# A change to a kernel

A Trainium2 kernel in raw Bass. Each change is traced through the code before it is run; then its result is given, and at the end why.

## The inputs

From the reference program:

~~~python
kernel_name = 'mk_seq_postln_d1_jaxref_r4_6ea101'
~~~

The reference program's inputs, by name, type and shape:

~~~text
L0_attn_u: float32 [1, 4096, 512]
L0_attn_W_in: float32 [512, 2320]
L0_attn_conv_w: float32 [4, 1280]
L0_attn_conv_b: float32 [1280]
L0_attn_dt_bias: float32 [16]
L0_attn_A_log: float32 [16]
L0_attn_D: float32 [16]
L0_attn_norm_scale: float32 [1024]
L0_attn_W_out: float32 [1024, 512]
L0_ffn_W_up: float32 [2048, 512]
L0_ffn_b_up: float32 [2048]
L0_ffn_W_down: float32 [256, 2048]
L0_ffn_b_down: float32 [256]
L0_ffn_W_q: float32 [1024, 256]
L0_ffn_keys: float32 [8, 64, 2, 64]
L0_ffn_down_embed: float32 [4096, 256]
L0_ffn_up_embed: float32 [4096, 512]
~~~

## The kernel

This version passes the check below. Parts that the changes do not touch are left out, as marked.

~~~python
from contextlib import ExitStack
import numpy as np
import concourse.bass as bass
from concourse import mybir
F32 = mybir.dt.float32
U32 = mybir.dt.uint32
ALU = mybir.AluOpType
ACT = mybir.ActivationFunctionType
AX = mybir.AxisListType
P = 128
T = 4096
D = 512
DI = 1024
NS = 128
NH = 16
HD = 64
TAPS = 4
CONV = DI + 2 * NS
DPROJ = 2 * DI + 2 * NS + NH
DC = 2048
DP = 256
EH = 8
TOP = 8
NK = 64
# ... lines 25 to 27 left out
NT = T // P
KD = D // P
KC = CONV // P
KX = DI // P
KU = DC // P
KP = DP // P
RING = 13
PICKS = EH * TOP
NG = 2 * EH
DTB = 8
# ... lines 38 to 44 stand in the diff
          dt_bias, A_log, D_cols, norm_cols, b_up, b_down, out):
    with ExitStack() as ctx:
        def sb(name, shape, dt=F32):
            return ctx.enter_context(nc.sbuf_tensor(name, shape, dt))
        def sem(name):
            return ctx.enter_context(nc.semaphore(name))
        w_in = sb("w_in", [P, KD, DPROJ])
        w_out = sb("w_out", [P, KX, D])
        w_up = sb("w_up", [P, KD, DC])
        w_down = sb("w_down", [P, KU, DP])
        w_key = sb("w_key", [P, KP, NG * NK])
        cst = sb("cst", [P, 4, P])
        ident, later, upto, ones = (cst[:, n, :] for n in range(4))
# ... lines 58 to 62 left out
        ncol = sb("ncol", [P, KX])
        bup = sb("bup", [P, KU])
        bdown = sb("bdown", [P, DP])
        small = sb("small", [P, 3, NH])
        steps = sb("steps", [P, NT, NH])
# ... lines 68 to 73 stand in the diff
        cur = sb("cur", [P, 2, NH])
        decay = sb("decay", [P, 2, NH])
        seg = sb("seg", [P, NH, P])
        bcb = sb("bcb", [P, 2, P])
        xdt = sb("xdt", [P, DI])
        xdec = sb("xdec", [P, DI])
        state = sb("state", [P, DI])
        x1 = sb("x1", [P, D])
        st6 = sb("st6", [P, 6])
        mv = sb("mv", [P, 2])
        sm = sb("sm", [P, 8])
        v1 = sb("v1", [P, NG, TOP])
        i1 = sb("i1", [P, NG, TOP], U32)
        v2 = sb("v2", [P, EH, TOP])
# ... lines 88 to 92 left out
        prob = sb("prob", [P, EH, TOP])
        psm = sb("psm", [P, 2, EH])
        hcur = sb("hcur", [P, DP])
        acc = sb("acc", [P, 2, D])
# ... lines 97 to 103 left out
        uT_v = ut[:, :].rearrange("p (k c) -> p k c", k=KD)
        btok, cbm = bcb[:, 0, :], bcb[:, 1, :]
# ... lines 106 to 121 stand in the diff
        key_stage = stage[0:HALF, NG * DP:WQ_END].rearrange("p (g c) -> p g c", g=NG)
        u_stage = [stage[:, a:a + DTB * D].rearrange("p (t k c) -> p t k c", t=DTB, k=KD) for a in (WQ_END, 0)]
# ... lines 124 to 126 left out
        ublk_in, ut_in, utok_in = [sem("ublk_in0"), sem("ublk_in1")], sem("ut_in"), sem("utok_in")
        row_in = [sem(f"row_in{n}") for n in range(RING)]
        out_done = sem("out_done")
        zeroed, const_made, expa_made = sem("zeroed"), sem("const_made"), sem("expa_made")
        keyw_mm, keyw_out = sem("keyw_mm"), sem("keyw_out")
        dt_mm, dt_raw, dt_act, dt_dve = sem("dt_mm"), sem("dt_raw"), sem("dt_act"), sem("dt_dve")
        xbc_mm, z_mm, seg_mm, xT_mm, cb_mm, yoff_mm, y_mm, st_mm = (
            sem(n) for n in ("xbc_mm", "z_mm", "seg_mm", "xT_mm", "cb_mm", "yoff_mm", "y_mm", "st_mm"))
        yT_mm, op_mm, x1T_mm, h1_mm, hp_mm, hT_mm, sim_mm, row_pe = (
            sem(n) for n in ("yT_mm", "op_mm", "x1T_mm", "h1_mm", "hp_mm", "hT_mm", "sim_mm", "row_pe"))
        hist_ok, raw_ok, tap_ok, xc_ok, z_ok, am_ok, e_ok, dec_ok = (
            sem(n) for n in ("hist_ok", "raw_ok", "tap_ok", "xc_ok", "z_ok", "am_ok", "e_ok", "dec_ok"))
        yT_ok, sq_ok, rms_ok, ln_ok, x1T_ok, h1_ok, hT_ok, exp_ok, hcur_ok, coef_ok, diag_ok, ln2_ok = (
            sem(n) for n in ("yT_ok", "sq_ok", "rms_ok", "ln_ok", "x1T_ok", "h1_ok", "hT_ok", "exp_ok", "hcur_ok",
                             "coef_ok", "diag_ok", "ln2_ok"))
        cur_ok, conv_ok, cbm_ok, xdt_ok, g_ok, xdec_ok, yoff_ok, y_half, y_ok, dcy_ok, st_ok, rr_ok, bn_ok, x1_ok, h_ok = (
            sem(n) for n in ("cur_ok", "conv_ok", "cbm_ok", "xdt_ok", "g_ok", "xdec_ok", "yoff_ok", "y_half", "y_ok",
                             "dcy_ok", "st_ok", "rr_ok", "bn_ok", "x1_ok", "h_ok"))
        top1_ok, top2_ok, hot_ok, pick_ok, ixy_ok, idx_ok, soft_ok, dot_ok, zp_ok, row_used, sum_ok, r2_ok, o_ok = (
            sem(n) for n in ("top1_ok", "top2_ok", "hot_ok", "pick_ok", "ixy_ok", "idx_ok", "soft_ok", "dot_ok",
# ... lines 147 to 150 left out
        def _(sp):
# ... lines 152 to 154 left out
            sp.dma_start(wq_stage, W_q.rearrange("(g n) c -> n g c", n=HALF)).then_inc(wq_in, 16)
            sp.dma_start(key_stage, keysT).then_inc(wq_in, 16)
            load_u_block(0)
            sp.wait_ge(keyw_mm, 4)
            load_u_block(1)
            for b in range(2, NT // DTB):
# ... lines 161 to 175 stand in the diff
                sp.dma_start(out[bass.ds(t, 1)].rearrange("t p c -> p (t c)"), obuf).then_inc(out_done, 16)
            load_u(1)
            with sp.Fori(2, NT) as i:
                load_u(i)
                store(i - 2)
                sp.sem_inc(sp_fence, 1)
            store(NT - 2)
            store(NT - 1)
            sp.wait_ge(out_done, 16 * NT + 16)
        @block.gpsimd
        def _(pool):
            pool.memset(epsc[:, :], EPS).then_inc(zeroed, 1)
# ... lines 188 to 210 stand in the diff
            for c in range(KP):
                for b in range(2):
                    for g in range(8):
                        gg = b * 8 + g
                        m = pe.matmul(bank[2 * c + b][:, g * NK:(g + 1) * NK], wq_stage[:, gg, c * P:(c + 1) * P],
# ... lines 216 to 227 left out
            pe.wait_ge(dt_raw, NT // DTB)
            pe.wait_ge(w_in_in, 16)
# ... lines 230 to 262 stand in the diff
                        n = PE_ROWS.index(k)
                        pe.wait_ge(diag_ok, len(PE_ROWS) * t + n + 1)
                        pe.matmul(bank[SUM][:, :], diag_c[:, n % DIAGS, :], ring[:, k % RING, DP:ROW],
                                  start=(n == 0), stop=(n == len(PE_ROWS) - 1)).then_inc(row_pe, 1)
            def tile(i, first, back, ahead):
# ... lines 268 to 299 stand in the diff
                    for hh in (2 * c, 2 * c + 1):
                        m = pe.matmul(at[:, col + hh % 2 * HD:col + hh % 2 * HD + HD], seg[:, hh, :],
                                      xdt[:, hh * HD:(hh + 1) * HD], start=False,
                                      stop=(c % 4 == 3 and hh % 2 == 1), skip_group_check=True)
                    if c % 4 == 3:
                        m.then_inc(y_mm, 1)
# ... lines 306 to 317 stand in the diff
                    pe.wait_ge(const_made, 2 * KX)
# ... lines 319 to 374 stand in the diff
            tile(NT - 1, False, True, False)
            for s in range(EH):
                weighted(NT - 1, s)
        @block.scalar
        def _(act):
            w_in_k = W_in.rearrange("(k p) n -> p k n", p=P)
            act.dma_start(w_in[:, :, DPROJ - NH:DPROJ], w_in_k[:, :, DPROJ - NH:DPROJ]).then_inc(wdt_in, 16)
# ... lines 382 to 390 left out
            act.dma_start(bdown[:, :], b_down).then_inc(w_small, 16)
# ... lines 392 to 404 left out
            def coefs(t, s):
                act.wait_ge(zp_ok, EH * t + s + 1)
                act.activation(coef[:, s * TOP:(s + 1) * TOP], zp[:, s * TOP:(s + 1) * TOP], ACT.Silu)\
                    .then_inc(coef_ok, 1)
                act.wait_ge(coef_ok, EH * t + s + 1)
                for k in PE_ROWS:
                    if k // TOP == s:
                        n = PE_ROWS.index(k)
                        if n >= DIAGS:
                            act.wait_ge(row_pe, len(PE_ROWS) * t + n - DIAGS + 1)
                        act.activation(diag_c[:, n % DIAGS, :], ident, ACT.Copy, scale=coef[:, k:k + 1])\
                            .then_inc(diag_ok, 1)
            def inputs(i, first):
                if not first:
                    act.wait_ge(conv_ok, KC * 3 * i)
                    act.activation(raw[:, :, 0:TAPS - 1], raw[:, :, P:P + TAPS - 1], ACT.Copy).then_inc(hist_ok, 1)
                    act.wait_ge(hist_ok, i)
# ... lines 422 to 433 stand in the diff
                for hh in range(NH):
                    m = act.activation(seg[:, hh, :], upto, ACT.Copy, scale=cur[:, 1, hh:hh + 1])
# ... lines 436 to 470 stand in the diff
                act.wait_ge(bn_ok, 4 * i + 3)
# ... lines 472 to 478 stand in the diff
                    act.activation(h1T[:, c, :], bank[UP_BANKS[b]][:, (c % 4) * P:(c % 4 + 1) * P], ACT.Silu,
# ... lines 480 to 486 stand in the diff
            def back_sqrt(t):
                act.wait_ge(sum_ok, 4 * t + 4)
                act.activation(smb[:, 0:1], mvb[:, 1:2], ACT.Sqrt, bias=epsc[:, :]).then_inc(ln2_ok, 1)
            def hand_over(i, first):
# ... lines 491 to 526 stand in the diff
            tile(NT - 1, False, True, False)
            for s in range(EH):
                coefs(NT - 1, s)
            back_sqrt(NT - 1)
        @block.vector
        def _(dve):
            for c in range(2 * KP):
                dve.wait_ge(keyw_mm, c + 1)
                dve.tensor_copy(w_key[:, c // 2, (c % 2) * BANK:(c % 2 + 1) * BANK], bank[c][:, :]).then_inc(keyw_out, 1)
            dve.wait_ge(w_small, 160)
            for c in range(KX):
                dve.tensor_scalar(diag_d[:, c, :], ident, dcol[:, c:c + 1], None, ALU.mult).then_inc(const_made, 1)
# ... lines 539 to 569 left out
            dve.wait_ge(zeroed, 3)
            def heads(ap):
                return ap.rearrange("p (n c) -> p n c", c=HD)
            def time_steps(i):
                dt_i = steps[:, bass.ds(i, 1), :]
                dve.tensor_scalar(cur[:, 0:1, :], dt_i, 1.0, None, ALU.mult).then_inc(cur_ok, 1)
                dve.scalar_tensor_tensor(out=cur[:, 1:2, :], in0=dt_i, scalar=-1.0, in1=small[:, 2:3, :],
                                         op0=ALU.mult, op1=ALU.mult).then_inc(cur_ok, 1)
            def convolve(i):
                for j in range(TAPS - 1):
                    for c in range(KC):
                        if j == 0:
                            dve.wait_ge(tap_ok, KC * i + c + 1)
                        else:
                            dve.wait_ge(conv_ok, KC * (3 * i + j - 1) + c + 1)
# ... lines 585 to 595 stand in the diff
                dve.tensor_tensor(cbm, cbm, upto, ALU.mult).then_inc(cbm_ok, 1)
                dve.wait_ge(xdt_ok, 2 * i + 2)
                dve.wait_ge(e_ok, 4 * i + 4)
                dve.tensor_tensor(heads(xdec[:, :]), heads(xdt[:, :]),
                                  seg[:, :, P - 1:P].to_broadcast([P, NH, HD]), ALU.mult).then_inc(xdec_ok, 1)
                dve.wait_ge(cbm_ok, i + 1)
                dve.wait_ge(xdec_ok, i + 1)
                dve.tensor_tensor(seg[:, :, :], seg[:, :, :], cbm.unsqueeze(1).to_broadcast([P, NH, P]),
                                  ALU.mult).then_inc(g_ok, 1)
            def scan_out(i):
                dve.wait_ge(yoff_mm, 2 * i + 2)
                dve.tensor_tensor(heads(state[:, :]), heads(state[:, :]),
# ... lines 608 to 619 stand in the diff
                    dve.wait_ge(y_half, 2 * i + b + 1)
                    dve.tensor_tensor(y[:, b * BANK:(b + 1) * BANK], y[:, b * BANK:(b + 1) * BANK],
                                      zs[:, b * BANK:(b + 1) * BANK], ALU.mult).then_inc(y_ok, 1)
                dve.wait_ge(dcy_ok, i + 1)
# ... lines 624 to 637 stand in the diff
                dve.wait_ge(bn_ok, 4 * i + 2)
                dve.sem_inc(dve_fence, 1)
                dve.bn_aggr(mv[:, :], st6[:, :]).then_inc(bn_ok, 1)
            def norm1(i):
                dve.wait_ge(ln_ok, i + 1)
                dve.reciprocal(sm[:, 4:5], sm[:, 3:4]).then_inc(bn_ok, 1)
                dve.wait_ge(bn_ok, 4 * i + 4)
# ... lines 645 to 666 stand in the diff
                    m = dve.max(out=v2[:, n, :], in_=allsc[:, n, :])
                m.then_inc(top2_ok, 1)
                dve.wait_ge(top2_ok, 4 * i + 1)
                dve.sem_inc(dve_fence, 1)
# ... lines 671 to 678 stand in the diff
                dve.tensor_scalar(bk[:, :], pk_v, TOP - 1, None, ALU.bitwise_and).then_inc(top2_ok, 1)
                hot_x = allsc.rearrange("p n (k a) -> p n k a", a=TOP)
                hot_y = hot.rearrange("p (n k) a -> p n k a", n=EH)
                for n, (place, one) in enumerate(((ak, hot_x), (bk, hot_y))):
                    dve.wait_ge(top2_ok, 4 * i + 3 + n)
                    dve.tensor_tensor(one.rearrange("p n k a -> p (n k) a"),
                                      place[:, :].unsqueeze(2).to_broadcast([P, PICKS, TOP]),
                                      iota[:, :].unsqueeze(1).to_broadcast([P, PICKS, TOP]),
                                      ALU.is_equal).then_inc(hot_ok, 1)
                for n, one in enumerate((hot_x, hot_y)):
                    dve.wait_ge(hot_ok, 2 * i + n + 1)
                    dve.tensor_tensor(one, one, i1[:, n * EH:(n + 1) * EH, :].unsqueeze(2).to_broadcast([P, EH, TOP, TOP]),
                                      ALU.mult).then_inc(pick_ok, 1)
                for n, one in enumerate((hot_x, hot_y)):
# ... lines 693 to 700 stand in the diff
                dve.wait_ge(soft_ok, 4 * i + 2)
                dve.reciprocal(psm[:, 1, :], psm[:, 0, :]).then_inc(soft_ok, 1)
# ... lines 703 to 714 stand in the diff
                dve.wait_ge(dot_ok, PICKS * t + (s + 1) * TOP)
                if s == 0:
# ... lines 717 to 722 stand in the diff
                        continue
# ... lines 724 to 729 stand in the diff
                    else:
                        dve.scalar_tensor_tensor(out=acc[:, n % 2, :], in0=ring[:, k % RING, DP:ROW],
                                                 scalar=coef[:, k:k + 1], in1=x1[:, :] if n == 0 else acc[:, n % 2, :],
                                                 op0=ALU.mult, op1=ALU.add).then_inc(row_used, 1)
            def back_stats(t):
                dve.wait_ge(row_used, len(DVE_ROWS) * (t + 1))
                dve.tensor_tensor(acc[:, 0, :], acc[:, 0, :], acc[:, 1, :], ALU.add).then_inc(sum_ok, 1)
                dve.wait_ge(sum_ok, 4 * t + 1)
                dve.wait_ge(row_pe, len(PE_ROWS) * (t + 1))
                dve.tensor_tensor(acc[:, 0, :], acc[:, 0, :], bank[SUM][:, :], ALU.add).then_inc(sum_ok, 1)
                dve.wait_ge(sum_ok, 4 * t + 2)
                dve.bn_stats(st6b[:, :], acc[:, 0, :]).then_inc(sum_ok, 1)
# ... lines 742 to 744 left out
            def back_norm(t):
                dve.wait_ge(ln2_ok, t + 1)
                dve.reciprocal(smb[:, 1:2], smb[:, 0:1]).then_inc(r2_ok, 1)
                dve.wait_ge(r2_ok, t + 1)
# ... lines 749 to 781 stand in the diff
            for c in range(KX):
                dve.tensor_scalar(w_out[:, c, :], w_out[:, c, :], ncol[:, c:c + 1], None, ALU.mult)\
                    .then_inc(const_made, 1)
            tile(0, True, False, True)
            with dve.Fori(1, NT - 1) as i:
                tile(i, False, True, True)
            tile(NT - 1, False, True, False)
# ... lines 789 to 795 stand in the diff
           L0_ffn_W_q, L0_ffn_keys, L0_ffn_down_embed, L0_ffn_up_embed):
    import concourse.bacc as bacc
# ... lines 798 to 837 left out
~~~

## The check

Each version is built for the chip and then run in the instruction-level simulator with its race detector on. The run must end, and the outputs must be finite and agree with the reference within bounds. A version can fail by a data race, a semaphore race, a deadlock, NaN or inf, wrong values, a read of memory that it has not written, or a refusal by the build. The simulator fills memory that was never written with NaN and refuses most reads of bytes that still belong to an earlier tile.

## Change 1, to the kernel above

~~~diff
--- before.py
+++ after.py
@@ -38,7 +38,7 @@
 EPS = 1e-5
 BANK = 512
 ON_PE = (2, 5)
-DIAGS = 4
+DIAGS = 3
 PE_ROWS = [k for k in range(PICKS) if k % TOP in ON_PE]
 DVE_ROWS = [k for k in range(PICKS) if k % TOP not in ON_PE]
 def build(nc, uT, u, W_in, W_out, W_upT, W_downT, W_q, keysT, embed, consts, iota8, conv_w, conv_b,
@@ -68,6 +68,7 @@
         epsc = sb("epsc", [P, 1])
         ring = sb("ring", [P, RING, ROW])
         ut = sb("ut", [P, D])
+        h = sb("h", [P, DP])
         raw = sb("raw", [P, KC, TAPS - 1 + P])
         xc = sb("xc", [P, KC, P])
         zs = sb("zs", [P, DI])
@@ -106,16 +107,16 @@
         y = xdt
         yT = xdec
         h1T = seg
+        u_tok = zs[:, D:DI]
         x1T = zs[:, 0:D].rearrange("p (k c) -> p k c", k=KD)
-        h = zs[:, D:D + DP]
         hT = zs[:, D + DP:DI].rearrange("p (k c) -> p k c", k=KP)
         allsc = xdt[:, 0:BANK].rearrange("p (n c) -> p n c", n=EH)
         hot = xdt[:, BANK:DI].rearrange("p (k c) -> p k c", k=PICKS)
-        obuf = xdt[:, BANK:DI]
+        obuf = acc[:, 1, :]
         bank = [ctx.enter_context(nc.psum_tensor(f"bank{n}", [P, BANK], F32)) for n in range(8)]
-        SUM = 5
-        SEG_BANKS = (6, 0, 1, 2)
-        UP_BANKS = (6, 7, 0, 3)
+        Z_BANKS, SEG_BANKS, XT_BANKS, MISC, YOFF_BANKS = (0, 2), (4, 1, 3, 0), (1, 3), 2, (4, 0)
+        Y_BANKS, ST_BANKS, YT_BANKS, OP, XBC_BANKS = (6, 7), (1, 3), (2, 4), 0, (6, 7, 1)
+        X1T, UP_BANKS, DOWN, HT, SIM_BANKS, SUM = 3, (2, 4, 0, 6), 7, 1, (6, 7), 5
         stage = ring[:, :, :].rearrange("p a b -> p (a b)")
         WQ_END = NG * DP + NG * NK
         wq_stage = stage[0:HALF, 0:NG * DP].rearrange("p (g c) -> p g c", g=NG)
@@ -161,15 +162,15 @@
                 sp.wait_ge(dt_mm, b - 1)
                 load_u_block(b)
             sp.dma_start(ut[:, :], uT[0]).then_inc(ut_in, 16)
-            sp.wait_ge(z_mm, 2)
-            sp.dma_start(ut[:, :], u[0]).then_inc(utok_in, 16)
+            sp.wait_ge(y_ok, 2)
+            sp.dma_start(u_tok, u[0]).then_inc(utok_in, 16)
             def load_u(i):
-                sp.wait_ge(bn_ok, 4 * i - 3)
+                sp.wait_ge(z_mm, 2 * i)
                 sp.sem_inc(sp_fence, 1)
                 sp.dma_start(ut[:, :], uT[bass.ds(i, 1)].rearrange("t p c -> p (t c)")).then_inc(ut_in, 16)
-                sp.wait_ge(z_mm, 2 * i + 2)
+                sp.wait_ge(y_ok, 2 * i + 2)
                 sp.sem_inc(sp_fence, 1)
-                sp.dma_start(ut[:, :], u[bass.ds(i, 1)].rearrange("t p c -> p (t c)")).then_inc(utok_in, 16)
+                sp.dma_start(u_tok, u[bass.ds(i, 1)].rearrange("t p c -> p (t c)")).then_inc(utok_in, 16)
             def store(t):
                 sp.wait_ge(o_ok, t + 1)
                 sp.sem_inc(sp_fence, 1)
@@ -188,23 +189,24 @@
             pool.memset(smb[:, :], 0.0).then_inc(out_done, 16)
             pool.memset(state[:, :], 0.0).then_inc(zeroed, 1)
             pool.memset(raw[:, :, 0:TAPS - 1], 0.0).then_inc(zeroed, 1)
-            def gathers(t):
+            def gathers(t, first):
                 pool.wait_ge(idx_ok, t + 1)
                 pool.sem_inc(pool_fence, 1)
                 for k in range(PICKS):
-                    if k >= RING:
-                        if k - RING in PE_ROWS:
-                            pool.wait_ge(row_pe, len(PE_ROWS) * t + PE_ROWS.index(k - RING) + 1)
+                    j, of = (k - RING, t) if k >= RING else (max(range(k, PICKS, RING)), t - 1)
+                    if k >= RING or not first:
+                        if j in PE_ROWS:
+                            pool.wait_ge(row_pe, len(PE_ROWS) * of + PE_ROWS.index(j) + 1)
                         else:
-                            pool.wait_ge(row_used, len(DVE_ROWS) * t + DVE_ROWS.index(k - RING) + 1)
+                            pool.wait_ge(row_used, len(DVE_ROWS) * of + DVE_ROWS.index(j) + 1)
                         pool.sem_inc(pool_fence, 1)
                     pool.indirect_dma_start(
                         out=ring[:, k % RING, :], out_offset=None, in_=embed,
                         in_offset=bass.IndirectOffsetOnAxis(ap=idx[:, k:k + 1], axis=0))\
                         .then_inc(row_in[k % RING], 16)
-            gathers(0)
+            gathers(0, True)
             with pool.Fori(1, NT) as t:
-                gathers(t)
+                gathers(t, False)
         @block.tensor
         def _(pe):
             pe.wait_ge(wq_in, 32)
@@ -230,33 +232,52 @@
             def xbc_proj(i, first):
                 pe.wait_ge(ut_in, 16 * i + 16)
                 if not first:
-                    pe.wait_ge(h1_ok, KU * i)
-                    pe.wait_ge(h_ok, i)
-                    pe.wait_ge(x1T_ok, i)
+                    pe.wait_ge(y_ok, 2 * i)
+                    pe.wait_ge(st_ok, 2 * i - 1)
                 for c in range(KC):
                     for k in range(KD):
-                        m = pe.matmul(bank[c // 4][:, (c % 4) * P:(c % 4 + 1) * P],
+                        m = pe.matmul(bank[XBC_BANKS[c // 4]][:, (c % 4) * P:(c % 4 + 1) * P],
                                       w_in[:, k, DI + c * P:DI + (c + 1) * P], uT_v[:, k, :],
                                       start=(k == 0), stop=(k == KD - 1))
                     if c in (3, 7, KC - 1):
                         m.then_inc(xbc_mm, 1)
-            def z_proj(i, first):
-                if not first:
-                    pe.wait_ge(hT_ok, i)
+            def lead(i, first, share):
                 for b in range(2):
                     for k in range(KD):
-                        m = pe.matmul(bank[3 + b][:, :], uT_v[:, k, :], w_in[:, k, b * BANK:(b + 1) * BANK],
+                        m = pe.matmul(bank[Z_BANKS[b]][:, :], uT_v[:, k, :], w_in[:, k, b * BANK:(b + 1) * BANK],
                                       start=(k == 0), stop=(k == KD - 1))
                     m.then_inc(z_mm, 1)
-            def segments(i, first):
-                if not first:
-                    pe.wait_ge(top1_ok, 3 * i)
+                    if b == 0:
+                        share(6)
+                pe.wait_ge(tap_ok, KC * (i + 1))
                 for b, at in enumerate(SEG_BANKS):
                     pe.wait_ge(am_ok, 4 * i + b + 1)
-                    if at < 3:
-                        pe.wait_ge(tap_ok, KC * i + min(4 * at + 4, KC))
+                    if b == 3:
+                        pe.wait_ge(z_ok, 2 * i + 1)
                     pe.matmul(bank[at][:, :], later, seg[:, 4 * b:4 * b + 4, :],
                               start=True, stop=True).then_inc(seg_mm, 1)
+                pe.wait_ge(xc_ok, i + 1)
+                for c in range(KX):
+                    if c % 4 == 0:
+                        pe.wait_ge(e_ok, 4 * i + 2 + c // 4)
+                    m = pe.transpose(bank[XT_BANKS[c // 4]][:, (c % 4) * P:(c % 4 + 1) * P], xc[:, c, :], ident)
+                    if c % 4 == 3:
+                        m.then_inc(xT_mm, 1)
+                pe.wait_ge(z_ok, 2 * i + 2)
+                pe.transpose(bank[MISC][:, 0:P], xc[:, KX, :], ident)
+                pe.matmul(bank[MISC][:, P:2 * P], xc[:, KX, :], xc[:, KX + 1, :], start=True, stop=True)
+                pe.matmul(bank[MISC][:, 2 * P:2 * P + NH], upto, cur[:, 1, :], start=True, stop=True)
+                pe.matmul(bank[MISC][:, 3 * P:3 * P + NH], ones, cur[:, 1, :], start=True, stop=True)\
+                    .then_inc(cb_mm, 1)
+                if first:
+                    pe.wait_ge(zeroed, 3)
+                else:
+                    pe.wait_ge(st_ok, 2 * i)
+                pe.wait_ge(e_ok, 4 * i + 4)
+                for b in range(2):
+                    pe.matmul(bank[YOFF_BANKS[b]][:, :], xc[:, KX + 1, :], state[:, b * BANK:(b + 1) * BANK],
+                              start=True, stop=True).then_inc(yoff_mm, 1)
+                share(7)
             def weighted(t, s):
                 for k in PE_ROWS:
                     if k // TOP == s:
@@ -268,32 +289,14 @@
                 def share(s):
                     if back:
                         weighted(i - 1, s)
-                pe.wait_ge(xc_ok, i + 1)
-                pe.wait_ge(z_ok, 2 * i + 2)
-                for c in range(KX):
-                    m = pe.transpose(bank[(7, 4)[c // 4]][:, (c % 4) * P:(c % 4 + 1) * P], xc[:, c, :], ident)
-                    if c % 4 == 3:
-                        m.then_inc(xT_mm, 1)
-                pe.transpose(bank[3][:, 0:P], xc[:, KX, :], ident)
-                pe.matmul(bank[3][:, P:2 * P], xc[:, KX, :], xc[:, KX + 1, :], start=True, stop=True)
-                pe.matmul(bank[3][:, 2 * P:2 * P + NH], upto, cur[:, 1, :], start=True, stop=True)
-                pe.matmul(bank[3][:, 3 * P:3 * P + NH], ones, cur[:, 1, :], start=True, stop=True)\
-                    .then_inc(cb_mm, 1)
-                if first:
-                    pe.wait_ge(zeroed, 3)
-                else:
-                    pe.wait_ge(st_ok, 2 * i)
-                pe.wait_ge(e_ok, 4 * i + 3)
-                for b in range(2):
-                    pe.matmul(bank[b][:, :], xc[:, KX + 1, :], state[:, b * BANK:(b + 1) * BANK],
-                              start=True, stop=True).then_inc(yoff_mm, 1)
-                share(0)
                 if first:
                     pe.wait_ge(const_made, KX)
+                else:
+                    pe.wait_ge(top1_ok, 3 * i)
                 pe.wait_ge(xdt_ok, 2 * i + 2)
                 pe.wait_ge(g_ok, i + 1)
                 for c in range(KX):
-                    at = bank[(6, 2)[c // 4]]
+                    at = bank[Y_BANKS[c // 4]]
                     col = (c % 4) * P
                     pe.matmul(at[:, col:col + P], xc[:, c, :], diag_d[:, c, :], start=(c % 4 == 0), stop=False,
                               skip_group_check=True)
@@ -306,12 +309,13 @@
                 pe.wait_ge(xdec_ok, i + 1)
                 pe.wait_ge(dec_ok, 3 * i + 3)
                 for b in range(2):
-                    pe.matmul(bank[(7, 4)[b]][:, :], btok, xdec[:, b * BANK:(b + 1) * BANK],
+                    pe.matmul(bank[ST_BANKS[b]][:, :], btok, xdec[:, b * BANK:(b + 1) * BANK],
                               start=True, stop=True).then_inc(st_mm, 1)
-                share(1)
+                share(0)
                 pe.wait_ge(y_ok, 2 * i + 2)
                 for c in range(KX):
-                    m = pe.transpose(bank[(3, 0)[c // 4]][:, (c % 4) * P:(c % 4 + 1) * P], y[:, c * P:(c + 1) * P], ident)
+                    m = pe.transpose(bank[YT_BANKS[c // 4]][:, (c % 4) * P:(c % 4 + 1) * P], y[:, c * P:(c + 1) * P],
+                                     ident)
                     if c % 4 == 3:
                         m.then_inc(yT_mm, 1)
                 if first:
@@ -319,56 +323,63 @@
                 for c in range(KX):
                     if c % 4 == 0:
                         pe.wait_ge(yT_ok, 2 * i + c // 4 + 1)
-                    m = pe.matmul(bank[1][:, :], yT[:, c * P:(c + 1) * P], w_out[:, c, :],
+                    m = pe.matmul(bank[OP][:, :], yT[:, c * P:(c + 1) * P], w_out[:, c, :],
                                   start=(c == 0), stop=(c == KX - 1))
                 m.then_inc(op_mm, 1)
+                share(1)
+                if ahead:
+                    xbc_proj(i + 1, False)
                 share(2)
                 pe.wait_ge(x1_ok, i + 1)
+                pe.wait_ge(st_ok, 2 * i + 2)
                 for k in range(KD):
-                    m = pe.transpose(bank[2][:, k * P:(k + 1) * P], x1[:, k * P:(k + 1) * P], ident)
+                    m = pe.transpose(bank[X1T][:, k * P:(k + 1) * P], x1[:, k * P:(k + 1) * P], ident)
                 m.then_inc(x1T_mm, 1)
-                share(3)
                 if first:
                     pe.wait_ge(w_up_in, 16)
                 pe.wait_ge(x1T_ok, i + 1)
-                pe.wait_ge(st_ok, 2 * i + 2)
                 for c in range(KU):
+                    if c == 12 and ahead:
+                        pe.wait_ge(tap_ok, KC * (i + 1) + 4)
                     for k in range(KD):
                         m = pe.matmul(bank[UP_BANKS[c // 4]][:, (c % 4) * P:(c % 4 + 1) * P],
                                       w_up[:, k, c * P:(c + 1) * P], x1T[:, k, :], start=(k == 0), stop=(k == KD - 1))
                     if c % 4 == 3:
                         m.then_inc(h1_mm, 1)
-                    if c == 7:
+                    if c == 3:
+                        share(3)
+                    if c == 11:
                         share(4)
                 if first:
                     pe.wait_ge(w_down_in, 16)
+                if ahead:
+                    pe.wait_ge(tap_ok, KC * (i + 1) + 8)
                 for c in range(KU):
                     if c % 4 == 0:
                         pe.wait_ge(h1_ok, KU * i + c + 4)
-                    m = pe.matmul(bank[1][:, 0:DP], h1T[:, c, :], w_down[:, c, :],
+                    m = pe.matmul(bank[DOWN][:, 0:DP], h1T[:, c, :], w_down[:, c, :],
                                   start=(c == 0), stop=(c == KU - 1))
                 m.then_inc(hp_mm, 1)
                 share(5)
                 pe.wait_ge(h_ok, i + 1)
+                if ahead:
+                    pe.wait_ge(tap_ok, KC * (i + 2))
                 for c in range(KP):
-                    m = pe.transpose(bank[4][:, c * P:(c + 1) * P], h[:, c * P:(c + 1) * P], ident)
+                    m = pe.transpose(bank[HT][:, c * P:(c + 1) * P], h[:, c * P:(c + 1) * P], ident)
                 m.then_inc(hT_mm, 1)
                 pe.wait_ge(hT_ok, i + 1)
                 for b in range(2):
                     for c in range(KP):
-                        m = pe.matmul(bank[6 + b][:, :], hT[:, c, :], w_key[:, c, b * BANK:(b + 1) * BANK],
+                        m = pe.matmul(bank[SIM_BANKS[b]][:, :], hT[:, c, :], w_key[:, c, b * BANK:(b + 1) * BANK],
                                       start=(c == 0), stop=(c == KP - 1))
                 m.then_inc(sim_mm, 1)
-                share(6)
                 if ahead:
-                    xbc_proj(i + 1, False)
-                share(7)
-                if ahead:
-                    z_proj(i + 1, False)
-                    segments(i + 1, False)
+                    lead(i + 1, False, share)
+                else:
+                    share(6)
+                    share(7)
             xbc_proj(0, True)
-            z_proj(0, True)
-            segments(0, True)
+            lead(0, True, lambda s: None)
             tile(0, True, False, True)
             with pe.Fori(1, NT - 1) as i:
                 tile(i, False, True, True)
@@ -422,12 +433,17 @@
                     act.wait_ge(y_mm, 2 * i)
                 for b in range(3):
                     n = min(4, KC - 4 * b)
+                    at = bank[XBC_BANKS[b]]
                     act.wait_ge(xbc_mm, 3 * i + b + 1)
                     act.activation(raw[:, 4 * b:4 * b + n, TAPS - 1:],
-                                   bank[b][:, 0:n * P].rearrange("p (a c) -> p a c", a=n), ACT.Copy).then_inc(raw_ok, 1)
+                                   at[:, 0:n * P].rearrange("p (a c) -> p a c", a=n), ACT.Copy).then_inc(raw_ok, 1)
                     for c in range(4 * b, 4 * b + n):
-                        act.activation(xc[:, c, :], bank[b][:, (c % 4) * P:(c % 4 + 1) * P], ACT.Identity,
+                        act.activation(xc[:, c, :], at[:, (c % 4) * P:(c % 4 + 1) * P], ACT.Identity,
                                        bias=cbias[:, c:c + 1], scale=taps[:, c, TAPS - 1:TAPS]).then_inc(tap_ok, 1)
+            def conv_silu(i):
+                act.wait_ge(conv_ok, KC * 3 * (i + 1))
+                act.activation(xc[:, :, :], xc[:, :, :], ACT.Silu).then_inc(xc_ok, 1)
+            def masked_steps(i, first):
                 act.wait_ge(cur_ok, 2 * i + 2)
                 if not first:
                     act.wait_ge(hp_mm, i)
@@ -436,35 +452,32 @@
                     if hh % 4 == 3:
                         m.then_inc(am_ok, 1)
             def gates(i, first):
-                act.wait_ge(conv_ok, KC * 3 * (i + 1))
-                act.activation(xc[:, :, :], xc[:, :, :], ACT.Silu).then_inc(xc_ok, 1)
                 for b in range(2):
                     act.wait_ge(z_mm, 2 * i + b + 1)
                     if b == 0 and not first:
                         act.wait_ge(sim_mm, i)
-                        act.wait_ge(hcur_ok, i)
-                    act.activation(zs[:, b * BANK:(b + 1) * BANK], bank[3 + b][:, :], ACT.Silu).then_inc(z_ok, 1)
+                    act.activation(zs[:, b * BANK:(b + 1) * BANK], bank[Z_BANKS[b]][:, :], ACT.Silu).then_inc(z_ok, 1)
             def decays(i, first):
                 for b, at in enumerate(SEG_BANKS):
                     act.wait_ge(seg_mm, 4 * i + b + 1)
                     act.activation(seg[:, 4 * b:4 * b + 4, :],
                                    bank[at][:, :].rearrange("p (a c) -> p a c", a=4), ACT.Exp).then_inc(e_ok, 1)
                 act.wait_ge(cb_mm, i + 1)
-                act.activation(decay[:, 0, :], bank[3][:, 2 * P:2 * P + NH], ACT.Exp).then_inc(dec_ok, 1)
-                act.activation(decay[:, 1, :], bank[3][:, 3 * P:3 * P + NH], ACT.Exp).then_inc(dec_ok, 1)
+                act.activation(decay[:, 0, :], bank[MISC][:, 2 * P:2 * P + NH], ACT.Exp).then_inc(dec_ok, 1)
+                act.activation(decay[:, 1, :], bank[MISC][:, 3 * P:3 * P + NH], ACT.Exp).then_inc(dec_ok, 1)
                 if not first:
                     act.wait_ge(st_mm, 2 * i)
                     act.wait_ge(g_ok, i)
-                act.activation(bcb[:, :, :], bank[3][:, 0:2 * P].rearrange("p (a c) -> p a c", a=2), ACT.Copy)\
+                act.activation(bcb[:, :, :], bank[MISC][:, 0:2 * P].rearrange("p (a c) -> p a c", a=2), ACT.Copy)\
                     .then_inc(dec_ok, 1)
-            def gated_rms(i):
+            def turn_y(i):
                 for b in range(2):
                     act.wait_ge(yT_mm, 2 * i + b + 1)
                     if b == 0:
                         act.wait_ge(st_mm, 2 * i + 2)
-                    act.activation(yT[:, b * BANK:(b + 1) * BANK], bank[(3, 0)[b]][:, :], ACT.Copy).then_inc(yT_ok, 1)
-                act.activation(y[:, :], y[:, :], ACT.Square, accum_out=sm[:, 0:1])\
-                    .then_inc(sq_ok, 1)
+                    act.activation(yT[:, b * BANK:(b + 1) * BANK], bank[YT_BANKS[b]][:, :], ACT.Copy).then_inc(yT_ok, 1)
+            def gated_rms(i):
+                act.activation(y[:, :], y[:, :], ACT.Square, accum_out=sm[:, 0:1]).then_inc(sq_ok, 1)
                 act.wait_ge(sq_ok, i + 1)
                 act.activation(sm[:, 1:2], sm[:, 0:1], ACT.Sqrt, scale=1.0 / DI, bias=epsc[:, :]).then_inc(rms_ok, 1)
             def deviation(i):
@@ -472,7 +485,7 @@
                 act.activation(sm[:, 3:4], mv[:, 1:2], ACT.Sqrt, bias=epsc[:, :]).then_inc(ln_ok, 1)
             def turn_x1(i):
                 act.wait_ge(x1T_mm, i + 1)
-                act.activation(x1T, bank[2][:, :].rearrange("p (a c) -> p a c", a=KD), ACT.Copy).then_inc(x1T_ok, 1)
+                act.activation(x1T, bank[X1T][:, :].rearrange("p (a c) -> p a c", a=KD), ACT.Copy).then_inc(x1T_ok, 1)
             def up_silu(i, b):
                 act.wait_ge(h1_mm, 4 * i + b + 1)
                 for c in range(4 * b, 4 * b + 4):
@@ -480,7 +493,7 @@
                                    bias=bup[:, c:c + 1]).then_inc(h1_ok, 1)
             def turn_h(i):
                 act.wait_ge(hT_mm, i + 1)
-                act.activation(hT, bank[4][:, 0:DP].rearrange("p (a c) -> p a c", a=KP), ACT.Copy).then_inc(hT_ok, 1)
+                act.activation(hT, bank[HT][:, 0:DP].rearrange("p (a c) -> p a c", a=KP), ACT.Copy).then_inc(hT_ok, 1)
             def soft_exp(i):
                 act.wait_ge(soft_ok, 4 * i + 1)
                 act.activation(prob[:, :, :], prob[:, :, :], ACT.Exp).then_inc(exp_ok, 1)
@@ -491,36 +504,46 @@
                 act.wait_ge(h_ok, i + 1)
                 if not first:
                     act.wait_ge(dot_ok, PICKS * i)
-                act.activation(hcur[:, :], h, ACT.Copy).then_inc(hcur_ok, 1)
+                act.activation(hcur[:, :], h[:, :], ACT.Copy).then_inc(hcur_ok, 1)
             def tile(i, first, back, ahead):
                 def share(s):
                     if back:
                         coefs(i - 1, s)
-                gates(i, first)
                 share(0)
-                decays(i, first)
+                turn_y(i)
                 share(1)
                 gated_rms(i)
                 share(2)
                 deviation(i)
+                turn_x1(i)
                 share(3)
-                turn_x1(i)
+                up_silu(i, 0)
+                if ahead:
+                    inputs(i + 1, False)
+                up_silu(i, 1)
                 share(4)
-                up_silu(i, 0)
-                up_silu(i, 1)
-                share(5)
                 up_silu(i, 2)
                 up_silu(i, 3)
+                if ahead:
+                    conv_silu(i + 1)
+                share(5)
+                turn_h(i)
+                if ahead:
+                    masked_steps(i + 1, False)
                 share(6)
-                turn_h(i)
+                if ahead:
+                    gates(i + 1, False)
+                    decays(i + 1, False)
                 share(7)
                 hand_over(i, first)
                 if back:
                     back_sqrt(i - 1)
                 soft_exp(i)
-                if ahead:
-                    inputs(i + 1, False)
             inputs(0, True)
+            masked_steps(0, True)
+            conv_silu(0)
+            gates(0, True)
+            decays(0, True)
             tile(0, True, False, True)
             with act.Fori(1, NT - 1) as i:
                 tile(i, False, True, True)
@@ -585,11 +608,9 @@
                         dve.scalar_tensor_tensor(out=xc[:, c, :], in0=raw[:, c, j:j + P], scalar=taps[:, c, j:j + 1],
                                                  in1=xc[:, c, :], op0=ALU.mult, op1=ALU.add).then_inc(conv_ok, 1)
             def scan_in(i, first):
-                if not first:
-                    dve.wait_ge(out_done, 16 * i)
                 for b in range(2):
                     dve.wait_ge(xT_mm, 2 * i + b + 1)
-                    dve.tensor_tensor(heads(xdt[:, b * BANK:(b + 1) * BANK]), heads(bank[(7, 4)[b]][:, :]),
+                    dve.tensor_tensor(heads(xdt[:, b * BANK:(b + 1) * BANK]), heads(bank[XT_BANKS[b]][:, :]),
                                       cur[:, 0, 8 * b:8 * b + 8].unsqueeze(2).to_broadcast([P, 8, HD]),
                                       ALU.mult).then_inc(xdt_ok, 1)
                 dve.wait_ge(dec_ok, 3 * i + 3)
@@ -608,12 +629,12 @@
                                   decay[:, 1, :].unsqueeze(2).to_broadcast([P, NH, HD]), ALU.mult).then_inc(dcy_ok, 1)
                 for b in range(2):
                     dve.wait_ge(y_mm, 2 * i + 2)
-                    dve.tensor_tensor(heads(y[:, b * BANK:(b + 1) * BANK]), heads(bank[b][:, :]),
+                    dve.tensor_tensor(heads(y[:, b * BANK:(b + 1) * BANK]), heads(bank[YOFF_BANKS[b]][:, :]),
                                       decay[:, 0, 8 * b:8 * b + 8].unsqueeze(2).to_broadcast([P, 8, HD]),
                                       ALU.mult).then_inc(yoff_ok, 1)
                 for b in range(2):
                     dve.wait_ge(yoff_ok, 2 * i + b + 1)
-                    dve.tensor_tensor(y[:, b * BANK:(b + 1) * BANK], y[:, b * BANK:(b + 1) * BANK], bank[(6, 2)[b]][:, :],
+                    dve.tensor_tensor(y[:, b * BANK:(b + 1) * BANK], y[:, b * BANK:(b + 1) * BANK], bank[Y_BANKS[b]][:, :],
                                       ALU.add).then_inc(y_half, 1)
                 dve.wait_ge(z_ok, 2 * i + 2)
                 for b in range(2):
@@ -624,14 +645,14 @@
                 for b in range(2):
                     dve.wait_ge(st_mm, 2 * i + b + 1)
                     dve.tensor_tensor(state[:, b * BANK:(b + 1) * BANK], state[:, b * BANK:(b + 1) * BANK],
-                                      bank[(7, 4)[b]][:, :], ALU.add).then_inc(st_ok, 1)
+                                      bank[ST_BANKS[b]][:, :], ALU.add).then_inc(st_ok, 1)
             def residual(i):
                 dve.wait_ge(rms_ok, i + 1)
                 dve.reciprocal(sm[:, 2:3], sm[:, 1:2]).then_inc(rr_ok, 1)
                 dve.wait_ge(rr_ok, i + 1)
                 dve.wait_ge(op_mm, i + 1)
                 dve.wait_ge(utok_in, 16 * i + 16)
-                dve.scalar_tensor_tensor(out=x1[:, :], in0=bank[1][:, :], scalar=sm[:, 2:3], in1=ut[:, :],
+                dve.scalar_tensor_tensor(out=x1[:, :], in0=bank[OP][:, :], scalar=sm[:, 2:3], in1=u_tok,
                                          op0=ALU.mult, op1=ALU.add).then_inc(bn_ok, 1)
                 dve.wait_ge(bn_ok, 4 * i + 1)
                 dve.bn_stats(st6[:, :], x1[:, :]).then_inc(bn_ok, 1)
@@ -645,22 +666,22 @@
                 dve.tensor_scalar(x1[:, :], x1[:, :], mv[:, 0:1], sm[:, 4:5], ALU.subtract, ALU.mult).then_inc(x1_ok, 1)
             def private(i):
                 dve.wait_ge(hp_mm, i + 1)
-                dve.tensor_tensor(h, bank[1][:, 0:DP], bdown[:, :], ALU.add).then_inc(h_ok, 1)
+                dve.tensor_tensor(h[:, :], bank[DOWN][:, 0:DP], bdown[:, :], ALU.add).then_inc(h_ok, 1)
             def top_halves(i):
                 dve.wait_ge(sim_mm, i + 1)
                 dve.sem_inc(dve_fence, 1)
                 for g in range(NG):
-                    m = dve.max(out=v1[:, g, :], in_=bank[6 + g // 8][:, (g % 8) * NK:(g % 8 + 1) * NK])
+                    m = dve.max(out=v1[:, g, :], in_=bank[SIM_BANKS[g // 8]][:, (g % 8) * NK:(g % 8 + 1) * NK])
                 m.then_inc(top1_ok, 1)
                 dve.wait_ge(top1_ok, 3 * i + 1)
                 dve.sem_inc(dve_fence, 1)
                 for g in range(NG):
-                    m = dve.max_index(i1[:, g, :], v1[:, g, :], bank[6 + g // 8][:, (g % 8) * NK:(g % 8 + 1) * NK])
+                    m = dve.max_index(i1[:, g, :], v1[:, g, :], bank[SIM_BANKS[g // 8]][:, (g % 8) * NK:(g % 8 + 1) * NK])
                 m.then_inc(top1_ok, 1)
                 dve.tensor_tensor(allsc.rearrange("p n (a b) -> p n a b", a=TOP),
                                   v1[:, 0:EH, :].unsqueeze(3).to_broadcast([P, EH, TOP, TOP]),
                                   v1[:, EH:NG, :].unsqueeze(2).to_broadcast([P, EH, TOP, TOP]), ALU.add).then_inc(top1_ok, 1)
-            def top_pairs(i):
+            def top_pairs(i, first):
                 dve.wait_ge(top1_ok, 3 * i + 3)
                 dve.sem_inc(dve_fence, 1)
                 for n in range(EH):
@@ -671,8 +692,6 @@
                 for n in range(EH):
                     m = dve.max_index(pk[:, n, :], v2[:, n, :], allsc[:, n, :])
                 m.then_inc(top2_ok, 1)
-                dve.tensor_tensor(prob[:, :, :], v2[:, :, :], v2[:, :, 0:1].to_broadcast([P, EH, TOP]), ALU.subtract)\
-                    .then_inc(soft_ok, 1)
                 dve.wait_ge(top2_ok, 4 * i + 2)
                 pk_v = pk[:, :, :].rearrange("p a b -> p (a b)")
                 dve.tensor_scalar(ak[:, :], pk_v, 3, None, ALU.logical_shift_right).then_inc(top2_ok, 1)
@@ -693,8 +712,17 @@
                     dve.wait_ge(pick_ok, 2 * i + n + 1)
                     dve.tensor_reduce(ixy[:, n, :], one.rearrange("p n k a -> p (n k) a"), AX.X, ALU.add).then_inc(ixy_ok, 1)
                 dve.wait_ge(ixy_ok, 2 * i + 2)
+                if not first:
+                    for k in range(PICKS - RING, PICKS):
+                        dve.wait_ge(row_in[k % RING], 16 * uses(k) * i)
                 dve.scalar_tensor_tensor(out=idx[:, :], in0=ixy[:, 0, :], scalar=float(NK), in1=ixy[:, 1, :],
                                          op0=ALU.mult, op1=ALU.add).then_inc(idx_ok, 1)
+            def shifted(i, first):
+                if not first:
+                    dve.wait_ge(zp_ok, EH * i)
+                dve.wait_ge(top2_ok, 4 * i + 1)
+                dve.tensor_tensor(prob[:, :, :], v2[:, :, :], v2[:, :, 0:1].to_broadcast([P, EH, TOP]), ALU.subtract)\
+                    .then_inc(soft_ok, 1)
             def softmax(i):
                 dve.wait_ge(exp_ok, i + 1)
                 dve.tensor_reduce(psm[:, 0, :], prob[:, :, :], AX.X, ALU.add).then_inc(soft_ok, 1)
@@ -703,12 +731,13 @@
                 dve.wait_ge(soft_ok, 4 * i + 3)
                 dve.tensor_tensor(prob[:, :, :], prob[:, :, :], psm[:, 1, :].unsqueeze(2).to_broadcast([P, EH, TOP]),
                                   ALU.mult).then_inc(soft_ok, 1)
-            def experts(t, s):
+            def uses(k):
+                return len(range(k % RING, PICKS, RING))
+            def experts(t, s, between=lambda: None):
                 if s == 0:
                     dve.wait_ge(hcur_ok, t + 1)
                 for k in range(s * TOP, (s + 1) * TOP):
-                    uses = len(range(k % RING, PICKS, RING))
-                    dve.wait_ge(row_in[k % RING], 16 * (uses * t + k // RING + 1))
+                    dve.wait_ge(row_in[k % RING], 16 * (uses(k) * t + k // RING + 1))
                     dve.scalar_tensor_tensor(out=ring[:, k % RING, 0:DP], in0=ring[:, k % RING, 0:DP], scalar=1.0,
                                              in1=hcur[:, :], op0=ALU.mult, op1=ALU.mult,
                                              accum_out=dots[:, k:k + 1]).then_inc(dot_ok, 1)
@@ -717,6 +746,7 @@
                     dve.wait_ge(soft_ok, 4 * t + 4)
                 dve.tensor_tensor(zp[:, s * TOP:(s + 1) * TOP], dots[:, s * TOP:(s + 1) * TOP], prob[:, s, :], ALU.mult)\
                     .then_inc(zp_ok, 1)
+                between()
                 dve.wait_ge(coef_ok, EH * t + s + 1)
                 for k in DVE_ROWS:
                     if k // TOP != s:
@@ -724,6 +754,8 @@
                     n = DVE_ROWS.index(k)
                     if n >= 2:
                         dve.wait_ge(row_used, len(DVE_ROWS) * t + n - 1)
+                    if n == 1:
+                        dve.wait_ge(out_done, 16 * t + 16)
                     if n == 1:
                         dve.tensor_scalar(acc[:, 1, :], ring[:, k % RING, DP:ROW], coef[:, k:k + 1], None, ALU.mult)\
                             .then_inc(row_used, 1)
@@ -749,33 +781,32 @@
                 dve.tensor_scalar(obuf, acc[:, 0, :], mvb[:, 0:1], smb[:, 1:2], ALU.subtract, ALU.mult)\
                     .then_inc(o_ok, 1)
             def tile(i, first, back, ahead):
-                def share(s):
+                def share(s, between=lambda: None):
                     if back:
-                        experts(i - 1, s)
+                        experts(i - 1, s, between)
+                    else:
+                        between()
+                scan_in(i, first)
                 share(0)
-                scan_in(i, first)
+                scan_out(i)
                 share(1)
-                scan_out(i)
-                share(2)
-                residual(i)
+                share(2, lambda: residual(i))
+                norm1(i)
                 share(3)
-                norm1(i)
                 share(4)
-                share(5)
-                private(i)
+                if ahead:
+                    time_steps(i + 1)
+                    convolve(i + 1)
+                share(5, lambda: private(i))
                 share(6)
                 top_halves(i)
-                share(7)
+                top_pairs(i, first)
+                share(7, lambda: shifted(i, first))
                 if back:
                     back_stats(i - 1)
-                if ahead:
-                    time_steps(i + 1)
-                top_pairs(i)
                 softmax(i)
                 if back:
                     back_norm(i - 1)
-                if ahead:
-                    convolve(i + 1)
             time_steps(0)
             convolve(0)
             dve.wait_ge(w_out_in, 16)
@@ -789,7 +820,6 @@
             for s in range(EH):
                 experts(NT - 1, s)
             back_stats(NT - 1)
-            dve.wait_ge(out_done, 16 * NT)
             back_norm(NT - 1)
 def kernel(L0_attn_u, L0_attn_W_in, L0_attn_conv_w, L0_attn_conv_b, L0_attn_dt_bias, L0_attn_A_log, L0_attn_D,
            L0_attn_norm_scale, L0_attn_W_out, L0_ffn_W_up, L0_ffn_b_up, L0_ffn_W_down, L0_ffn_b_down,
~~~

### Trace

1. The diff, hunk by hunk.
- `DIAGS` goes from 4 to 3: slots of `diag_c` and the `row_pe` wait in `coefs`.
- `h` becomes its own [P, 256] buffer.
- `u_tok = zs[:, D:DI]`; `obuf` moves to `acc[:, 1, :]`; the PSUM banks are renamed and reassigned.
- SP: the `uT` load waits `z_mm`, and the `u` load waits `y_ok` and lands in `u_tok`.
- Pool: `gathers` gains `first`, with ring waits across tiles.
- PE: `xbc_proj` is moved earlier and `lead` is added; the shares are reordered.
- ACT: `conv_silu`, `masked_steps` and `turn_y` are split out; order changed.
- DVE: `scan_in` loses its `out_done` wait, `experts` gains one at `n == 1`; `between` and `shifted` are added; the tile order changes; the tail wait on `out_done` goes.

2. Does `DIAGS = 3` let ACT overwrite a slot in use? For n >= 3 ACT waits `row_pe` 16t + n - 2, the row that last held the slot. For n = 0..2 of tile t, slots 0, 2, 1 were last read by rows 15, 14, 13 of t-1. ACT waits `zp_ok` 8t+1, which DVE issues after `back_stats(t-1)`, and that waits `row_pe` 16t. Ordered. Can the tighter wait block? Share s now needs the first PE row of share s-1. In PE, each share s-1 stands before any work that depends on ACT's share s: share 3 follows up-chunk group 0, share 4 follows c = 11, share 5 follows the down product. No cycle there.

3. PSUM banks, first writer after each reader.
- XBC (6, 7, 1) for i+1: `y_ok` 2(i+1) covers the Y reads, `st_ok` 2(i+1)-1 covers bank 1.
- X1T on 3: `st_ok` 2i+2.
- UP (2, 4, 0, 6): `yT_ok` was waited for 2 and 4, `x1_ok` follows the OP read of 0, and `tap_ok` KC(i+1)+4 covers bank 6.
- DOWN on 7: `tap_ok` +8. HT on 1: `tap_ok` KC(i+2).
- SIM (6, 7): all `h1_ok` and `h_ok` precede.
- Z (0, 2): all `h1_ok`.
- SEG (4, 1, 3, 0): `hT_ok`, `x1T_ok`, then `z_ok` 2i+1 for bank 0.
- XT (1, 3): `e_ok` 4i+2 and 4i+3. MISC on 2: `z_ok` 2i+2. YOFF (4, 0): `e_ok` 4i+4.
- Y (6, 7): `top1_ok` 3i. In the tiles SUM keeps 5 for itself.
The Trainium skill's PSUM page makes any two engines in one bank and quadrant an error; every handover above has a wait.

4. `u_tok` overlaps the second half of `zs` and `hT`. Is the load early? `sp.wait_ge(y_ok, 2 * i + 2)` follows the `zs` read for b = 1. `turn_h(i)` writes `hT` only after `hT_mm`, which needs `h_ok`, which needs `hp_mm`, back through `x1_ok` to `residual(i)`, the reader of `u_tok`. `gates(i+1)` waits `sim_mm`. Closed.

5. `ut`: `load_u(i)` waits `z_mm` 2i, issued after both readers of tile i-1, since matmuls complete in program order. Closed.

6. `obuf = acc[:, 1, :]`. Who holds the next tile's write to `acc` slot 1 until the store has read it? The line `if n == 1: dve.wait_ge(out_done, 16 * t + 16)`. `DVE_ROWS` starts 0, 1, 3, so n = 1 is k = 1, which belongs to s = 0. Values: `out_done` gets 16 from `pool.memset(smb...)`, then 16 per store. t = 0 needs 16: the memset alone meets it. t = 1 needs 32: `store(0)` must finish. The data hazard is covered. Can the store be issued in time, though?

7. SP's order, with the printed unchanged lines `load_u(1)`, then `Fori(2, NT)`: `load_u(i)`, `store(i - 2)`.
- Start: `uT[0]`, wait `y_ok` 2, `u[0]`.
- `load_u(1)`: wait `z_mm` 2, `uT[1]`, wait `y_ok` 4, `u[1]`.
- i = 2: `load_u(2)`: wait `z_mm` 4, `uT[2]`, wait `y_ok` 2*2+2 = 6, `u[2]`; only then `store(0)`.
So `store(0)` stands behind `y_ok` 6.

8. Who brings `y_ok` to 6? It is incremented in `scan_out`, twice per tile: tile 0 gives 2, tile 1 gives 4, tile 2 gives 6. DVE's `tile` now reads `scan_in(i, first)`, `share(0)`, `scan_out(i)`. In tile 2, `share(0)` runs `experts(1, 0)`, which at n = 1 waits `out_done` 16*1+16 = 32. The queue is in order, so `scan_out(2)` cannot start until that wait passes.

9. The circle for tile 2: DVE in `experts(1, 0)` waits `out_done` >= 32; that needs `store(0)`; SP is in `load_u(2)` waiting `y_ok` >= 6; that needs `scan_out(2)`, behind the DVE wait. Does another increment break it? The printed increments of `out_done` are the `smb` memset and the stores, and SP's final `sp.wait_ge(out_done, 16 * NT + 16)` agrees with exactly one memset plus NT stores. `y_ok` has no printed increment outside `scan_out`. Before the change the second `load_u` wait was `z_mm` 2i+2 = 6, issued by PE at the end of tile 1, so `store(0)` could go before tile 2's scan. With `y_ok` that margin is gone. Nothing about timing can open the circle.

10. Is tile 2 reached, or does something stop earlier? In tile 1, DVE runs `experts(0, 0)` with `out_done` 16, met. `back_norm(0)` increments `o_ok` in tile 1. SP passes `y_ok` 4 in tile 1, issues `u[1]`, and `residual(1)` gets `utok_in` 32. ACT share 5 follows `conv_silu(2)`, which needs `convolve(2)`, placed before DVE share 5. `private` runs between `zp` and the `coef_ok` wait, so `hp_mm`, which PE issues before share 5, suffices. PE share 6 needs ACT share 6, which stands ahead of `gates`. DVE share 7 needs row 63, which needs row 50, PE's share 6. `top_pairs(1)` waits rows 51..63 of tile 0: their slots come from rows 38..50, all used by share 6. Tile 1 completes.

11. Remaining places. `gathers` across tiles waits on the last user of each slot. `prob` in `shifted` waits `zp_ok` 8i, after the last `zp` read. `idx` is rewritten only after the `row_in` counts, so the indirect reads are done. `scan_in` rewriting `xdt` follows `top_pairs` on DVE and the ACT square through `rms_ok`. No race shows in tiles 0 and 1.

12. Weighing: one fault, certain on every schedule, first met in tile 2. DVE holds at `out_done` 32, SP holds at `y_ok` 6, and PE, ACT and Pool then run dry. No earlier race or value fault shows, so the forecast is that the run will stop in a deadlock.

Verdict before the run: it deadlocks (chance of passing: 3 in 100).

### Result

The version deadlocked.

~~~text
DeadlockException: Deadlock detected!
simulate(): machine quiescent with 22 timeline(s) still parked — deadlock:
  Core 0: DVE waits for SP, SP waits for DVE.
  The program has branches, so an instruction said to be still to come may never run.
  Core 0: DVE is stuck at I-2932 (TensorScalarPtr, kernel.py:760): out_done (Sem124) is 16 and must be >= 32. SP I-99 (DMACopy, kernel.py:1
~~~

## Trying a fix

Step 9 found this: the message's DVE wait on `out_done` (16, needs 32) is `experts(1, 0)`. SP's line is cut off. The repair is to issue `store(i - 2)` after the `uT` load that tile i-1 needs, but before the `y_ok` wait of tile i.

~~~diff
--- before.py
+++ after.py
@@ -165,8 +165,9 @@
             sp.wait_ge(y_ok, 2)
             sp.dma_start(u_tok, u[0]).then_inc(utok_in, 16)
-            def load_u(i):
+            def load_u(i, between=lambda: None):
                 sp.wait_ge(z_mm, 2 * i)
                 sp.sem_inc(sp_fence, 1)
                 sp.dma_start(ut[:, :], uT[bass.ds(i, 1)].rearrange("t p c -> p (t c)")).then_inc(ut_in, 16)
+                between()
                 sp.wait_ge(y_ok, 2 * i + 2)
                 sp.sem_inc(sp_fence, 1)
@@ -178,6 +179,5 @@
             load_u(1)
             with sp.Fori(2, NT) as i:
-                load_u(i)
-                store(i - 2)
+                load_u(i, lambda: store(i - 2))
                 sp.sem_inc(sp_fence, 1)
             store(NT - 2)
~~~

`store(0)` now needs only `o_ok` 1, which comes at the end of tile 1, so `out_done` reaches 32 before `scan_out(2)`. `uT[2]` still precedes it, so `xbc_proj(2)` in tile 1 is fed. Later iterations repeat this order, and the tail still makes NT stores. No count or space changes. The remaining risk is a fault in tile 2 or later, where the first run never arrived; none shows in the printed waits. Chance of passing: 86 in 100.

The patched version passed the check.

The run confirms that the order ends; it was simulated, not run on a chip. The patch cures the fault and gives up nothing: `o_ok` i-1 comes in tile i-1, before `y_ok` 2i+2.

Three remarks in the forecast are wrong. `store(0)` does not need "only `o_ok` 1": `y_ok` 4 and `z_mm` 4 stand ahead. DVE had arrived in tile 2. The loop and the tail together make NT stores.

## Why change 1 failed

The rule comes from the code: each queue runs its waits in order, so a store is held by every wait ahead of it. The order `load_u`, then `store`, was in the passing kernel too; there the second wait was `z_mm` 2i+2, which PE meets at the end of tile i-1, before the next scan.

A chip would hang too; the Trainium skill's page on debugging hangs lists unsatisfiable semaphore waits as a cause.

The trace in hindsight. Steps 7 to 9 decided it, and they hold. The message confirms DVE's side and the circle with SP; SP's side rests on the code. DVE stuck in `experts(1, 0)` stands in tile 2, so step 10's claim is borne out for DVE's part of tile 1.

The bank and buffer checks in steps 2 to 5 and 11 go beyond the failing run. The patched version passed with the buffer and bank lines unchanged, which supports those checks in the simulator only.

To carry over. When a wait on an in-order queue is moved to a later event, check what stands behind it on that queue, here an output store, and whether the event, directly or through other engines, depends on what that work signals.
